# A change to a kernel

A Trainium2 kernel in raw Bass. Each change is traced through the code before it is run; then its result is given, and at the end why.

## The inputs

From the reference program:

~~~python
kernel_name = 'mk_adj_resnorm_d2_adj_r2_0a8c50'
~~~

The reference program's inputs, by name, type and shape:

~~~text
x: float32 [8, 1024, 512]
adj: float32 [8, 1024, 1024]
L0_gnn_mean_relation: float32 [4]
L0_gnn_precision_relation: float32 [4]
L0_gnn_W: float32 [4, 128, 512]
L1_gnn_router_w: float32 [512, 4]
L1_gnn_router_b: float32 [4]
L1_gnn_expert_w: float32 [4, 512, 512]
L1_gnn_bn_gamma: float32 [4, 512]
L1_gnn_bn_beta: float32 [4, 512]
~~~

## The kernel

This version passes the check below. Parts that the changes do not touch are left out, as marked.

~~~python
from contextlib import ExitStack
import concourse.bass as bass
from concourse import mybir
ALU = mybir.AluOpType
ACT = mybir.ActivationFunctionType
F32 = mybir.dt.float32
F16 = mybir.dt.float16
I32 = mybir.dt.int32
AX_X = mybir.AxisListType.X
P = 128
LN_EPS = 1e-5
BN_EPS = 1e-5
# ... lines 13 to 15 left out
ADJ_SCALE = 2.0 ** 10
X1_SCALE = 2.0 ** 8
OUT_EPS = LN_EPS * X1_SCALE ** 2
Z_SCALE = 2.0
W_SCALE = 2.0 ** 8
SOLO = 2
OTHERS = (0, 1, 3)
COLUMN = {0: 0, 1: 1, 3: 2, 2: 3}
ADJ_RING = 3
X_RING = 10
RING = 6
Z_LAG = 10
O_LAG = 14
def wait(eng, sem, value):
    if value > 0:
        eng.wait_ge(sem, value)
def gnn_program(nc, x, adj, mean_rel, prec_rel, w0, router_w, router_b, expert_w, gamma, beta, x1_spill,
                out_spill, w_planes, out):
    NB, NR, D = x.shape
    NK = mean_rel.shape[0]
    E = expert_w.shape[0]
    T = NR // P
    C = D // P
    G = 4
    HALF = NR // 2
    TILES = NB * T
    KW = D // NK
    LAST = TILES + O_LAG + 2
    KEPT = TILES - O_LAG - 1
    assert T == 8 and C == 4 and NK == 4 and HALF == 512 and KW == P and E == 4
    with ExitStack() as ctx:
        def sb(name, shape, dt=F32):
            return ctx.enter_context(nc.sbuf_tensor(name, shape, dt))
        def sem(name):
            return ctx.enter_context(nc.semaphore(name))
        def sems(name, n):
            return [sem(f"{name}{i}") for i in range(n)]
        adj_in = sb("adj_in", [P, ADJ_RING, NR])
# ... lines 54 to 57 left out
        w0T = sb("w0T", [P, 2, C, D], F16)
        x_turn = sb("x_turn", [P, 2, 2, 2, C, P], F16)
        adj_cut = sb("adj_cut", [P, 2, 2, NR], F16)
        wgt = sb("wgt", [P, 2, NK - 1, NR])
        zT = sb("zT", [P, 2, 2, C, HALF], F16)
        o_stage = sb("o_stage", [P, 2, HALF])
        ident = sb("ident", [P, P])
        ones = sb("ones", [1, P])
        ones_h = sb("ones_h", [P, 2], F16)
# ... lines 67 to 73 stand in the diff
        rest = sb("rest", [P, 1])
        y_stat = sb("y_stat", [P, 2, 6])
        y_mv = sb("y_mv", [P, 2, 2, 2])
        neg_mean = sb("neg_mean", [P, 2, 2])
        rstd = sb("rstd", [P, 2, 2])
        o_stat = sb("o_stat", [P, 2, C, 2, 6])
        o_mv = sb("o_mv", [P, NB, C, 2])
# ... lines 81 to 88 left out
        sc_int = sb("sc_int", [1, 2], I32)
        hot_row = sb("hot_row", [1, NB, E])
        hot = sb("hot", [P, NB, E])
        hot_part = sb("hot_part", [P, NB, E])
        gamT = sb("gamT", [P, E, C])
        betT = sb("betT", [P, E, C])
        e_sum = sb("e_sum", [P, E, 2 * C])
# ... lines 96 to 106 stand in the diff
        ps_o = ctx.enter_context(nc.psum_tensor("ps_o", [P, 512], F32))
        ps_s = ctx.enter_context(nc.psum_tensor("ps_s", [P, 512], F32))
        tot = ps_t[:].rearrange("p a n -> p (a n)")
# ... lines 110 to 112 left out
        x1_stored, o_stored = sems("x1_stored", X_RING // 2), sems("o_stored", 2)
        w_landed, w0_landed = sem("w_landed"), sem("w0_landed")
        experts_landed, planes_stored = sems("experts_landed", E), sem("planes_stored")
# ... lines 116 to 130 stand in the diff
        pool_half, pool_var, pool_rstd = sem("pool_half"), sem("pool_var"), sem("pool_rstd")
        pool_as, pool_ah, pool_al = (sem(f"pool_{k}") for k in ("as", "ah", "al"))
        pool_xs, pool_xh, pool_xl = (sem(f"pool_{k}") for k in ("xs", "xh", "xl"))
        pool_neg, pool_x1, pool_1h, pool_1l = (sem(f"pool_{k}") for k in ("neg", "x1", "1h", "1l"))
        o_back, x1_back, y_stored = (sems(name, RING) for name in ("o_back", "x1_back", "y_stored"))
        xT, x_cut = x_turn[:, 0], x_turn[:, 1]
        def flat(tensor, names):
            return tensor.rearrange(f"p {names} -> p ({names})")
        PART = T * D // 2
        wgt_flat = flat(wgt[:], "a k n")
        adjT_flat = flat(adjT[:], "a h t n").bitcast(F32)
        x1p_flat = flat(x1p[:], "a h t n").bitcast(F32)
        zT_flat = flat(zT[:], "a h c n").bitcast(F32)
        def part(whole, i, at=0):
            return whole[:, at + i * PART:at + (i + 1) * PART]
# ... lines 146 to 152 stand in the diff
                   [part(wgt_flat, 0), flat(adj_cut[:], "a h n").bitcast(F32)],
                   [flat(x_turn[:], "s a h c n").bitcast(F32), flat(w0T[:], "a c n").bitcast(F32)],
                   parts(adjT_flat, 2),
                   parts(adjT_flat, 4),
                   [part(x1p_flat, 3), flat(w_sel[:], "a c n").bitcast(F32)]]
        y_areas = [None,
                   parts(adjT_flat, 0),
                   parts(x1p_flat, 0),
                   [part(flat(adj_in[:], "a n"), 0), part(x1p_flat, 2)],
                   parts(adjT_flat, 6),
# ... lines 163 to 169 stand in the diff
        def y_row(i, t):
            return y_buf[i][t // G][:, t % G, :]
        early_in = flat(adjT[:, 1], "h t n").bitcast(F32).rearrange("p (e n) -> p e n", e=E)
        late_in = flat(w_sel[:], "a c n").bitcast(F32)
        plane_buf = [flat(x1p[:, 1], "h t n").rearrange("p (e a n) -> p e a n", e=2, a=2),
                     flat(zT[:], "a h c n").rearrange("p (e a n) -> p e a n", e=2, a=2)]
# ... lines 176 to 186 left out
        def landed(sems_, n):
            return sems_[n % RING], n // RING * 32 + (32 if n % RING else 0)
        END_ROWS = NB * T - G
        def even_rows(j):
            return (j + 1) // 2 if j <= END_ROWS else END_ROWS // 2 + j - END_ROWS
        def is_even(j):
            return j % 2 == 0 or j >= END_ROWS
        def second_bank(u):
            return u > KEPT and u % 2 == 1
        def ps_out(u):
            return ps_t[:, 0, :] if second_bank(u) else ps_o[:]
        def out_unit(u):
            half, k = u % T // G, u % G
# ... lines 200 to 206 stand in the diff
            adj_tiles = adj.rearrange("b (t p) n -> (b t) p n", p=P)
            x_tiles = x.rearrange("b (t p) n -> (b t) p n", p=P)
            x1_pairs = x1_spill.rearrange("b (g t p) n -> (b g) p t n", t=2, p=P)
            def load_adj(m):
                wait(sp, act_solo, m - ADJ_RING + 1)
                sp.dma_start(adj_in[:, m % ADJ_RING, :], adj_tiles[m]).then_inc(adj_landed[m % ADJ_RING], 16)
# ... lines 213 to 218 left out
            def turn_adj(m):
# ... lines 220 to 222 left out
                if t == 0:
                    wait(sp, pe_z, (b - 2) * T + G)
                if t == G:
                    wait(sp, pe_z, (b - 2) * T + T)
                sp.wait_ge(pool_al, m + 1)
                sp.dma_start_transpose(adjT[:, b % 2, :, :, t * P:(t + 1) * P].rearrange("p h t n -> p (h t) n"),
                                       flat(adj_cut[:, m % 2], "h n")).then_inc(adj_turned[m % 2], 16)
            def turn_x(m):
                wait(sp, pe_h, m - 1)
                sp.wait_ge(pool_xl, m + 1)
                sp.dma_start_transpose(xT[:, m % 2].rearrange("p h c n -> p (h c) n"),
                                       flat(x_cut[:, m % 2], "h c n")).then_inc(x_turned[m % 2], 16)
# ... lines 235 to 240 stand in the diff
            load_adj(1)
            load_x(1)
            load_x(2)
# ... lines 244 to 249 left out
            for n in range(LAST):
                b, u = n // T, n - O_LAG
                if n % 2 == 0 and 0 <= n - 4 < TILES - T:
                    pair = (n - 4) // 2
                    sp.wait_ge(pool_x1, 2 * pair + 2)
                    at = 2 * pair % X_RING
# ... lines 256 to 270 left out
                if 0 <= u - 1 < KEPT:
                    half, k = (u - 1) % T // G, (u - 1) % G
                    sp.wait_ge(act_o, u)
                    dst = out_spill.rearrange("b (c p) n -> b c p n", p=P)[(u - 1) // T, k, :, half * HALF:(half + 1) * HALF]
# ... lines 275 to 288 left out
            def fetch_o(n):
                i, b = n % RING, batch_of(n)
                if n == 1:
                    sp.wait_ge(o_stored[0], KEPT // 2 * 16 + 16)
                    sp.wait_ge(dve_ws, NK * (TILES - 1))
                    for half in (slice(0, HALF // 2), slice(HALF // 2, HALF)):
                        sp.dma_start(o_chunk(i, 0)[:, half], out_spill[b, 0:P, half]).then_inc(o_back[i], 16)
                elif 1 < n < NB:
                    if n == 2:
                        sp.wait_ge(pe_h, TILES)
                    elif n == 3:
                        sp.wait_ge(pe_z, TILES - T)
                    elif n == 4:
                        sp.wait_ge(pe_z, TILES)
                    elif n == 5:
                        sp.wait_ge(pe_o, TILES)
                    else:
                        sp.wait_ge(pe_back, (n - RING + 1) * T)
                        wait(sp, *landed(o_back, n - RING))
                    for k in range(2):
                        sp.wait_ge(o_stored[k], (b + 1) * T * 8)
                    for h in range(2):
                        src = out_spill.rearrange("b (h c p) n -> b h p c n", h=2, p=P)[b, h]
# ... lines 312 to 327 stand in the diff
                    sp.wait_ge(act_solo, TILES)
                elif n in (1, 2):
                    sp.wait_ge(pe_z, TILES - T)
                for pair in range(b * G, (b + 1) * G):
                    sp.wait_ge(x1_stored[pair % 5], 16 * (pair // 5 + 1))
                for g in range(2):
# ... lines 334 to 346 stand in the diff
        def _(pool):
            g = nc.gpsimd
            def cut_adj(m):
                tile, cut = adj_in[:, m % ADJ_RING, :], adj_cut[:, m % 2]
                pool.wait_ge(adj_landed[m % ADJ_RING], 16 * (m // ADJ_RING + 1))
                g.tensor_scalar(tile, tile, ADJ_SCALE, 1.0, ALU.mult, ALU.mult).then_inc(pool_as, 1)
                pool.wait_ge(pool_as, m + 1)
                wait(pool, adj_turned[m % 2], 16 * (m // 2))
                g.tensor_scalar(cut[:, 0, :], tile, 1.0, 1.0, ALU.mult, ALU.mult).then_inc(pool_ah, 1)
                pool.wait_ge(pool_ah, m + 1)
                g.tensor_tensor(cut[:, 1, :], tile, cut[:, 0, :], ALU.subtract).then_inc(pool_al, 1)
# ... lines 358 to 366 left out
            def norm_pair(p):
# ... lines 368 to 376 left out
                for m in (2 * p, 2 * p + 1):
                    b, t = m // T, m % T
                    row = x_in[:, m % X_RING, :]
# ... lines 380 to 382 left out
                    if t == 0:
                        wait(pool, pe_z, (b - 1) * T)
                        if b == 1:
                            pool.wait_ge(planes_stored, 16 * E)
                    g.tensor_scalar(x1p[:, b % 2, 0, t, :], row, 1.0, 1.0, ALU.mult, ALU.mult).then_inc(pool_1h, 1)
                    pool.wait_ge(pool_1h, m + 1)
                    g.tensor_tensor(x1p[:, b % 2, 1, t, :], row, x1p[:, b % 2, 0, t, :], ALU.subtract).then_inc(pool_1l, 1)
            g.memset(minus_half[:], -0.5).then_inc(pool_half, 1)
            g.memset(ident[:], 0.0).then_inc(pool_const, 1)
            pool.wait_ge(pool_const, 1)
# ... lines 393 to 398 stand in the diff
            for n in range(TILES + 4):
                if n + 1 < TILES:
                    cut_adj(n + 1)
                if n + 2 < TILES:
# ... lines 403 to 469 stand in the diff
            def weigh_others(n):
                act.wait_ge(act_sq, NK * n + NK - 1)
                w = flat(wgt[:, n % 2], "k n")
                s.activation(w, w, ACT.Exp, scale=-1.0).then_inc(act_w, 1)
            def weigh_solo(n):
                act.wait_ge(act_sq, NK * n + NK)
                wait(act, dve_ws, NK * n - 1)
                s.activation(tot, adj_in[:, n % ADJ_RING, :], ACT.Exp, scale=-1.0).then_inc(act_solo, 1)
            def sum_reciprocal(m):
                act.wait_ge(dve_tot, 3 * m + 3)
                s.activation(tot, tot, ACT.Ln, scale=SUM_SCALE).then_inc(act_ln, 1)
                act.wait_ge(act_ln, m + 1)
                s.activation(tot, tot, ACT.Exp, scale=-1.0).then_inc(act_rec, 1)
            for n in range(LAST):
                if n < TILES:
                    act.wait_ge(pool_as, n + 1)
# ... lines 486 to 492 stand in the diff
                    act.wait_ge(experts_landed[e], 16)
                    s.activation(planes(e)[:, 0, part_], expert_in(e)[:, part_], ACT.Copy, scale=W_SCALE).then_inc(act_whi, 1)
                u = n - Z_LAG - 1
                if 0 <= u < TILES:
                    half, k = u % T // G, u % G
                    act.wait_ge(pe_z, u + 1)
                    if k == 0:
                        wait(act, pe_o, u - G)
                    if u == 0:
                        act.wait_ge(planes_stored, 16 * E)
                    s.activation(zT[:, 0, half, k, :], ps_z[:, u % 2, :], ACT.Copy,
                                 scale=Z_SCALE / (ADJ_SCALE * X1_SCALE)).then_inc(act_z, 1)
                u = n - O_LAG - 1
                if 0 <= u < TILES:
                    k = u % G
                    act.wait_ge(pe_o, u + 1)
                    if u >= KEPT:
                        act.wait_ge(dve_ws, NK * (TILES if u // T == NB - 1 else TILES - 1))
                        for j in range(2):
                            act.wait_ge(adj_turned[j], 16 * TILES // 2)
# ... lines 513 to 524 stand in the diff
                    for c in range(C):
                        act.wait_ge(pe_w0, c + 1)
                        s.activation(w0T[:, 0, c, :], w0_banks[c], ACT.Copy, scale=W0_SCALE).then_inc(act_w0, 1)
# ... lines 528 to 558 stand in the diff
                if n < NB:
                    relu(n, (0, 1))
                if 0 <= n - 2:
                    odd_squares(n - 2, 1)
                if n < NB:
# ... lines 564 to 595 stand in the diff
                    v.scalar_tensor_tensor(out=w0T[:, 1, c, :], in0=w0_banks[c], scalar=W0_SCALE, in1=w0T[:, 0, c, :],
                                           op0=ALU.mult, op1=ALU.subtract).then_inc(dve_w0, 1)
                dve.wait_ge(router_landed, 32)
# ... lines 599 to 602 left out
            done = [0]
            def then(ins):
                done[0] += 1
                ins.then_inc(dve_bn, 1)
                dve.wait_ge(dve_bn, done[0])
            def expert_shares():
                dve.wait_ge(pe_hot, 1)
                then(v.tensor_copy(hot[:], ps_s[:, 64:64 + NB * E].rearrange("p (b e) -> p b e", b=NB)))
                then(v.tensor_reduce(e_cnt[:], hot[:].rearrange("p b e -> p e b"), AX_X, ALU.add))
                then(v.tensor_scalar(e_cnt[:], e_cnt[:], 1.0 / NR, None, ALU.max))
                then(v.reciprocal(e_cnt[:], e_cnt[:]))
                for b in range(NB):
                    last = v.tensor_tensor(hot_part[:, b, :], hot[:, b, :], e_cnt[:], ALU.mult)
                then(last)
# ... lines 617 to 622 stand in the diff
                b = n // T - 1
                if k == 0:
                    dve.wait_ge(pe_score, b + 1)
                    step = v.scalar_tensor_tensor(out=sc, in0=ps_s[0:1, 8:8 + E], scalar=1.0 / (NR * X1_SCALE),
                                                  in1=rb[:], op0=ALU.mult, op1=ALU.add)
                else:
                    dve.wait_ge(dve_routing, 4 * b + k)
                if k == 1:
                    step = v.reduce_max(sc_max[:], sc, AX_X)
# ... lines 632 to 642 left out
            def low_z(u):
                dve.wait_ge(act_z, u + 1)
                half, k = u % T // G, u % G
                v.scalar_tensor_tensor(out=zT[:, 1, half, k, :], in0=ps_z[:, u % 2, :],
                                       scalar=Z_SCALE / (ADJ_SCALE * X1_SCALE), in1=zT[:, 0, half, k, :],
                                       op0=ALU.mult, op1=ALU.subtract).then_inc(dve_z, 1)
            def y_stats(m):
                dve.wait_ge(dve_y, m + 1)
                v.bn_stats(y_stat[:, m % 2, :], x_in[:, m % X_RING, :]).then_inc(dve_stat, 1)
            def y_mean_var(m):
                dve.wait_ge(dve_stat, m + 1)
                wait(dve, pool_x1, m // 2 * 2 - 2)
                v.memset(pad, 0.0)
# ... lines 656 to 663 stand in the diff
                    for c in range(C):
                        last = v.bn_aggr(o_mv[:, b, c, :], o_stat[:, b % 2, c, :, :].rearrange("p h s -> p (h s)"))
                    last.then_inc(dve_omv, 1)
            def row_sums(m):
                dve.wait_ge(act_rec, m + 1)
                for j in range(NK - 1):
                    v.scalar_tensor_tensor(out=wgt[:, m % 2, j, :], in0=wgt[:, m % 2, j, :],
                                           scalar=SUM_SCALE / W0_SCALE, in1=tot, op0=ALU.mult, op1=ALU.mult,
                                           accum_out=wsum[:, m % 2, j:j + 1]).then_inc(dve_ws, 1)
                    route(m + 1, j)
                dve.wait_ge(dve_ws, NK * m + NK - 1)
# ... lines 675 to 679 left out
            def weighted(m):
# ... lines 681 to 683 left out
                row = x_in[:, m % X_RING, :]
                for k in range(NK):
                    f = slice(k * KW, (k + 1) * KW)
                    last = v.scalar_tensor_tensor(out=row[:, f], in0=ps_h[:, m % 2, f],
# ... lines 688 to 698 left out
            for n in range(LAST):
# ... lines 700 to 712 left out
                if n % T == 3 and 0 < n // T <= NB:
# ... lines 714 to 717 left out
                    v.tensor_tensor(sumT[:], sumT[:], ps_s[:, C:2 * C], ALU.add).then_inc(dve_sumT, 1)
# ... lines 719 to 721 left out
                else:
                    for k in range(5):
                        route(n, k)
                if n < TILES:
                    sums(n)
                if n == 0:
# ... lines 728 to 771 stand in the diff
                if j == NB * T - 1:
                    dve.wait_ge(dve_mv2, d)
                v.memset(pad, 0.0)
                v.bn_aggr(r_mv[:, j // T % 4, j % T, :], y_stat[:, d % 2, :]).then_inc(dve_mv2, 1)
            dve.wait_ge(pool_1l, TILES)
            dve.wait_ge(dve_mv, TILES)
            for j in range(NB * T + 2):
                if j < NB * T:
# ... lines 780 to 786 stand in the diff
                    if is_even(j):
                        v.tensor_tensor(row, ps_y[t % 4], row, ALU.add).then_inc(dve_y2, 1)
                    else:
                        v.scalar_tensor_tensor(out=row, in0=ps_y[t % 4], scalar=1.0, in1=row, op0=ALU.mult, op1=ALU.add,
                                               accum_out=r_mv[:, n % 4, t, 0:1]).then_inc(dve_y2, 1)
                if 0 <= j - 1 < NB * T and is_even(j - 1):
# ... lines 793 to 798 stand in the diff
            PRODUCTS = ((0, 0), (0, 1), (1, 0))
            pe.wait_ge(pool_const, 2)
            pe.wait_ge(w0_landed, 16)
            for c in range(C):
                for n in range(NK):
                    last = te.transpose(w0_banks[c][:, n * P:(n + 1) * P], w0_in[:, n, c * P:(c + 1) * P], ident[:])
                last.then_inc(pe_w0, 1)
            pe.wait_ge(dve_w0, C + 2)
            def mean(b, half):
                for c in range(C):
                    for t in range(half * G, (half + 1) * G):
                        for side in range(2):
                            at = half * C + c
                            last = te.matmul(ps_s[:, at:at + 1], x1p[:, b % 2, side, t, c * P:(c + 1) * P], ones_h[:, 0:1],
                                             start=(t % G + side == 0), stop=(t % G == G - 1 and side == 1))
                return last
            def h_product(n):
                pe.wait_ge(x_turned[n % 2], 16 * (n // 2 + 1))
                wait(pe, dve_y, n - 1)
                for c in range(C):
                    for i, (left, right) in enumerate(PRODUCTS):
                        last = te.matmul(ps_h[:, n % 2, :], xT[:, n % 2, left, c, :], w0T[:, right, c, :],
                                         start=(c + i == 0), stop=(c == C - 1 and i == 2))
                last.then_inc(pe_h, 1)
            def z_product(u):
                b, half, k = u // T, u % T // G, u % G
# ... lines 825 to 830 left out
                for t in range(T):
                    for i, (left, right) in enumerate(PRODUCTS):
                        last = te.matmul(ps_z[:, u % 2, :], x1p[:, b % 2, left, t, k * P:(k + 1) * P],
# ... lines 834 to 836 left out
            def o_product(u):
                half, k = u % T // G, u % G
# ... lines 839 to 845 left out
                for c in range(C):
                    for i, (left, right) in enumerate(PRODUCTS):
                        last = te.matmul(ps_out(u), w_sel[:, left, c, k * P:(k + 1) * P], zT[:, right, half, c, :],
                                         start=(c + i == 0), stop=(c == C - 1 and i == 2))
                last.then_inc(pe_o, 1)
            for n in range(LAST):
                if n % T == 4 and 0 < n // T <= NB:
                    b = n // T - 1
                    pe.wait_ge(dve_sumT, 2 * b + 2)
                    for c in range(C):
                        last = te.matmul(ps_s[0:1, 8:8 + E], sumT[:, c:c + 1], rw[:, c, :],
# ... lines 857 to 868 left out
                if n % T == 6 and 0 <= n - 6 < TILES:
                    b = n // T
                    pe.wait_ge(pool_1l, b * T + G)
                    wait(pe, dve_route, b)
                    mean(b, 0)
# ... lines 874 to 882 stand in the diff
                                            ident[:])
                    last.then_inc(pe_back, 1)
_INS = ['x', 'adj', 'L0_gnn_mean_relation', 'L0_gnn_precision_relation', 'L0_gnn_W', 'L1_gnn_router_w',
        'L1_gnn_router_b', 'L1_gnn_expert_w', 'L1_gnn_bn_gamma', 'L1_gnn_bn_beta']
def kernel(**inputs):
# ... lines 888 to 897 left out
    nb, rows, width = inputs['x'].shape
    x1_spill = nc.dram_tensor("x1_spill", (nb, rows, width), F32, kind="Internal").ap()
    out_spill = nc.dram_tensor("out_spill", (nb, width, rows), F32, kind="Internal").ap()
# ... lines 901 to 906 left out
~~~

## The check

Each version is built for the chip and then run in the instruction-level simulator with its race detector on. The run must end, and the outputs must be finite and agree with the reference within bounds. A version can fail by a data race, a semaphore race, a deadlock, NaN or inf, wrong values, a read of memory that it has not written, or a refusal by the build. The simulator fills memory that was never written with NaN and refuses most reads of bytes that still belong to an earlier tile.

## Change 1, to the kernel above

~~~diff
--- before.py
+++ after.py
@@ -67,7 +67,7 @@
         neg_mu = sb("neg_mu", [P, NK])
         two_var = sb("two_var", [P, NK])
         root = sb("root", [P, NK])
-        root_sq = sb("root_sq", [P, NK])
+        spread_of = sb("spread_of", [P, NK])
         eps = sb("eps", [P, 3])
         minus_half = sb("minus_half", [P, T])
         wsum = sb("wsum", [P, 2, NK])
@@ -96,11 +96,10 @@
         e_cnt = sb("e_cnt", [P, E])
         e_sq = sb("e_sq", [P, E, C])
         e_lnv = sb("e_lnv", [P, E, C])
-        e_scale = sb("e_scale", [P, E, C])
-        e_bias = sb("e_bias", [P, E, C])
-        b_scale = sb("b_scale", [P, NB, C])
-        b_bias = sb("b_bias", [P, NB, C])
-        eps_bn, pad = (eps[:, k:k + 1] for k in range(2))
+        e_part = sb("e_part", [P, E, 2 * C])
+        e_sb = sb("e_sb", [P, E, 2 * C])
+        b_sb = sb("b_sb", [P, NB, 2 * C])
+        eps_bn, eps_out, pad = (eps[:, k:k + 1] for k in range(3))
         ps_t = ctx.enter_context(nc.psum_tensor("ps_t", [P, 2, 512], F32))
         ps_z = ctx.enter_context(nc.psum_tensor("ps_z", [P, 2, 512], F32))
         ps_h = ctx.enter_context(nc.psum_tensor("ps_h", [P, 2, 512], F32))
@@ -116,15 +115,17 @@
         gauss_landed, router_landed, bn_landed = sem("gauss_landed"), sem("router_landed"), sem("bn_landed")
         pe_h, pe_z, pe_o = (sem(f"pe_{k}") for k in ("h", "z", "o"))
         pe_mean, pe_score, pe_w0, pe_hot, pe_back = (sem(f"pe_{k}") for k in ("mean", "score", "w0", "hot", "back"))
-        act_root, act_sq, act_w, act_solo = (sem(f"act_{k}") for k in ("root", "sq", "w", "solo"))
+        act_sq, act_w, act_solo = (sem(f"act_{k}") for k in ("sq", "w", "solo"))
         act_ln, act_rec, act_z, act_o = (sem(f"act_{k}") for k in ("ln", "rec", "z", "o"))
         act_w0 = sem("act_w0")
         act_bn, act_relu, act_ssq, act_out = (sem(f"act_{k}") for k in ("bn", "relu", "ssq", "out"))
-        pool_odd, pool_even, pool_std, pool_out = (sem(f"pool_{k}") for k in ("odd", "even", "std", "out"))
+        pool_small, pool_std, pool_out = (sem(f"pool_{k}") for k in ("small", "std", "out"))
+        act_last, dve_out = sem("act_last"), sem("dve_out")
         dve_tot, dve_ws, dve_rest, dve_y, dve_stat, dve_mv = (
             sem(f"dve_{k}") for k in ("tot", "ws", "rest", "y", "stat", "mv"))
         dve_z, dve_ostat, dve_omv, dve_sumT = (sem(f"dve_{k}") for k in ("z", "ostat", "omv", "sumT"))
-        dve_routing, dve_route, dve_alpha, dve_const = (sem(f"dve_{k}") for k in ("routing", "route", "alpha", "const"))
+        dve_routing, dve_route = sem("dve_routing"), sem("dve_route")
+        pool_alpha, pool_gauss = sem("pool_alpha"), sem("pool_gauss")
         dve_w0, dve_wlo, dve_bn = sem("dve_w0"), sem("dve_wlo"), sem("dve_bn")
         dve_y2, dve_stat2, dve_mv2 = (sem(f"dve_{k}") for k in ("y2", "stat2", "mv2"))
         act_whi, pool_const, pool_nmr = sem("act_whi"), sem("pool_const"), sem("pool_nmr")
@@ -146,7 +147,7 @@
         def parts(whole, i):
             return [part(whole, i), part(whole, i + 1)]
         r_mv = adj_in[:, 2, 0:8 * T].rearrange("p (i t s) -> p i t s", i=4, s=2)
-        r_neg, r_std, r_nmr = (adj_in[:, 2, k * 4 * T:(k + 1) * 4 * T].rearrange("p (i t) -> p i t", i=4) for k in (2, 3, 4))
+        r_std, r_nmr = (adj_in[:, 2, k * 4 * T:(k + 1) * 4 * T].rearrange("p (i t) -> p i t", i=4) for k in (2, 3))
         FIRST_KEPT = (TILES - T) % X_RING
         assert FIRST_KEPT + G == X_RING
         o_areas = [parts(wgt_flat, 1),
@@ -163,7 +164,7 @@
                    parts(zT_flat, 0)]
         o_buf = [[h.rearrange("p (c n) -> p c n", c=C // 2) for h in o] for o in o_areas]
         y_buf = [[x_in[:, FIRST_KEPT:X_RING, :], x_in[:, 0:G, :]]] + [
-            [h.rearrange("p (t n) -> p t n", t=G) for h in y] for y in y_areas[1:]]
+            [h.rearrange("p (t n) -> p t n", t=G) for h in y] for y in y_areas[1:] + o_areas[2:4]]
         bn_a = o_stage[:, 1, 0:2 * NB * C * E]
         def o_chunk(i, k):
             return o_buf[i][k // 2][:, k % 2, :]
@@ -200,7 +201,7 @@
             if u >= KEPT:
                 return o_chunk(0 if u // T == NB - 1 else 1, k)[:, half * HALF:(half + 1) * HALF]
             return o_stage[:, k % 2, :]
-        BN_VAR, BN_DONE = 12, 19
+        BN_VAR, BN_DONE, BN_ALL = 16, 21, 23
         block = ctx.enter_context(nc.Block())
         @block.sync
         def _(sp):
@@ -235,6 +236,7 @@
             def load_expert(e):
                 sp.dma_start(expert_in(e).rearrange("p (c k) -> p c k", c=C),
                              expert_w.rearrange("e (c p) k -> e p c k", p=P)[e]).then_inc(experts_landed[e], 16)
+            sp.dma_start(two_var[:], prec_rel.rearrange("(o k) -> o k", o=1).broadcast_to([P, NK])).then_inc(gauss_landed, 16)
             load_adj(0)
             load_x(0)
             sp.dma_start(w0_in, w0.rearrange("n o d -> o n d")).then_inc(w0_landed, 16)
@@ -312,16 +314,18 @@
                         sp.dma_start(o_buf[i][h], src).then_inc(o_back[i], 16)
             def store_y(n):
                 for g in range(2):
-                    sp.wait_ge(pool_out, min(n * T + (g + 1) * G, (NB - 2) * T + G + (n == NB - 1) * (G + g * 2)))
-                    if n >= NB - 2 and g == 1:
-                        sp.wait_ge(act_out, G if n == NB - 2 else G + 2)
+                    if n < NB - 2 or g == 0:
+                        sp.wait_ge(pool_out, n * T + (g + 1) * G - (G if n == NB - 1 else 0))
+                    elif n == NB - 2:
+                        sp.wait_ge(act_out, G)
+                    else:
+                        sp.wait_ge(dve_out, G)
                     dst = out.rearrange("b (g t p) n -> b g p t n", g=2, p=P)[batch_of(n), g]
-                    sp.dma_start(dst, y_buf[n % RING][g]).then_inc(y_stored[n % RING], 16)
+                    sp.dma_start(dst, y_buf[n][g]).then_inc(y_stored[n % RING], 16)
             def fetch_x1(n):
                 i, b = n % RING, batch_of(n)
                 if n >= RING:
-                    sp.wait_ge(y_stored[i], 32)
-                    wait(sp, *landed(x1_back, n - RING))
+                    sp.wait_ge(pe_back, (n - RING + 3) * T)
                 elif n == 5:
                     sp.wait_ge(pe_o, TILES)
                 elif n == 3:
@@ -334,13 +338,20 @@
                     if n == 3 and g == 1:
                         sp.wait_ge(pe_z, TILES)
                     src = x1_spill.rearrange("b (g t p) n -> b g p t n", g=2, p=P)[b, g]
-                    sp.dma_start(y_buf[i][g], src).then_inc(x1_back[i], 16)
-            for n in range(NB + RING):
+                    sp.dma_start(y_buf[n][g], src).then_inc(x1_back[i], 16)
+            for n in range(RING):
                 fetch_o(n)
-                if 0 <= n - RING < NB:
-                    store_y(n - RING)
-                if 0 < n < NB:
+                if n > 0:
                     fetch_x1(n)
+            fetch_o(6)
+            store_y(0)
+            fetch_o(7)
+            store_y(1)
+            fetch_x1(6)
+            store_y(2)
+            fetch_x1(7)
+            for n in range(3, NB):
+                store_y(n)
             for i in range(RING):
                 sp.wait_ge(y_stored[i], len(range(i, NB, RING)) * 32)
         @block.gpsimd
@@ -393,6 +404,17 @@
             g.affine_select(out=ident[:], in_=ident[:], compare_op=ALU.not_equal, fill=1.0, base=0,
                             pattern=[[-1, P]], channel_multiplier=1).then_inc(pool_const, 1)
             g.iota(iota_i[:], pattern=[[1, E]], base=0, channel_multiplier=0).then_inc(pool_const, 1)
+            pool.wait_ge(gauss_landed, 32)
+            pool.wait_ge(pool_half, 1)
+            g.tensor_tensor(two_var[:], two_var[:], two_var[:], ALU.mult).then_inc(pool_alpha, 1)
+            pool.wait_ge(pool_alpha, 1)
+            g.tensor_scalar(two_var[:], two_var[:], 1e-14, 2.0, ALU.add, ALU.mult).then_inc(pool_alpha, 1)
+            pool.wait_ge(pool_alpha, 2)
+            g.tensor_tensor(root[:], two_var[:], minus_half[:, 0:NK], ALU.pow).then_inc(pool_alpha, 1)
+            g.tensor_scalar(neg_mu[:], neg_mu[:], -1.0, 1.0, ALU.mult, ALU.mult).then_inc(pool_alpha, 1)
+            pool.wait_ge(pool_alpha, 4)
+            g.tensor_scalar(spread_of[:], root[:], 1.0 / ADJ_SCALE, 1.0, ALU.mult, ALU.mult).then_inc(pool_gauss, 1)
+            g.tensor_tensor(neg_mu[:], neg_mu[:], root[:], ALU.mult).then_inc(pool_gauss, 1)
             cut_adj(0)
             cut_x(0)
             cut_x(1)
@@ -403,67 +425,50 @@
                     cut_x(n + 2)
                 if n % 2 == 1 and 0 <= n - 3 < TILES:
                     norm_pair((n - 3) // 2)
-            def odd_means(n, h):
-                rows = slice(h * G + 1, h * G + G, 2)
-                pool.wait_ge(dve_y2, n * T + h * G + G)
-                g.tensor_scalar(r_neg[:, n % 4, rows], r_mv[:, n % 4, rows, 0], -1.0 / D, 1.0,
-                                ALU.mult, ALU.mult).then_inc(pool_odd, 1)
             smalls = [0, 0]
             def inverse_std(n, first, last):
                 at, even, odd = n % 4, slice(first, last, 2), slice(first + 1, last, 2)
-                if n * T + first == END_ROWS:
-                    even, odd = slice(first, last), None
                 pool.wait_ge(dve_mv2, even_rows(n * T + last))
-                g.tensor_scalar(r_neg[:, at, even], r_mv[:, at, even, 0], -1.0, 1.0, ALU.mult, ALU.mult).then_inc(pool_even, 1)
-                g.tensor_scalar(r_std[:, at, even], r_mv[:, at, even, 1], 1.0, OUT_EPS, ALU.mult, ALU.add).then_inc(pool_even, 1)
-                smalls[0] += 2
-                if odd:
-                    pool.wait_ge(act_ssq, n * T + last - even_rows(n * T + last))
-                    g.tensor_scalar(r_std[:, at, odd], r_mv[:, at, odd, 1], 1.0 / D, OUT_EPS, ALU.mult, ALU.add).then_inc(pool_even, 1)
-                    smalls[0] += 1
-                pool.wait_ge(pool_even, smalls[0])
+                g.tensor_scalar(r_std[:, at, even], r_mv[:, at, even, 1], 1.0, OUT_EPS, ALU.mult, ALU.add).then_inc(pool_small, 1)
+                pool.wait_ge(act_ssq, n * G + last // 2)
+                g.tensor_scalar(r_std[:, at, odd], r_mv[:, at, odd, 1], float(D) ** -3, OUT_EPS, ALU.mult, ALU.add).then_inc(pool_small, 1)
+                g.tensor_scalar(r_mv[:, at, odd, 0], r_mv[:, at, odd, 0], 1.0 / D, 1.0, ALU.mult, ALU.mult).then_inc(pool_small, 1)
+                smalls[0] += 3
+                pool.wait_ge(pool_small, smalls[0])
                 g.tensor_tensor(r_std[:, at, first:last], r_std[:, at, first:last], minus_half[:, 0:last - first],
                                 ALU.pow).then_inc(pool_std, 1)
                 smalls[1] += 1
                 pool.wait_ge(pool_std, smalls[1])
             def minus_mean_over_std(n, first, last):
-                rows = slice(first, last)
-                g.tensor_tensor(r_nmr[:, n % 4, rows], r_neg[:, n % 4, rows], r_std[:, n % 4, rows], ALU.mult).then_inc(pool_nmr, 1)
+                at, rows = n % 4, slice(first, last)
+                g.tensor_tensor(r_nmr[:, at, rows], r_mv[:, at, rows, 0], r_std[:, at, rows], ALU.mult).then_inc(pool_nmr, 1)
+                pool.wait_ge(pool_nmr, 1)
+                g.tensor_scalar(r_nmr[:, at, rows], r_nmr[:, at, rows], -1.0, 1.0, ALU.mult, ALU.mult).then_inc(pool_nmr, 1)
             def norm_rows(n, rows):
                 for t in rows:
-                    row = y_row(n % RING, t)
-                    g.tensor_scalar(row, row, r_neg[:, n % 4, t:t + 1], r_std[:, n % 4, t:t + 1],
-                                    ALU.add, ALU.mult).then_inc(pool_out, 1)
+                    row = y_row(n, t)
+                    g.tensor_scalar(row, row, r_mv[:, n % 4, t, 0:1], r_std[:, n % 4, t:t + 1],
+                                    ALU.subtract, ALU.mult).then_inc(pool_out, 1)
             for n in range(NB):
-                odd_means(n, 0)
-                if n > 0:
-                    inverse_std(n - 1, 0, T)
-                    if n == NB - 1:
-                        minus_mean_over_std(n - 1, G, T)
-                    norm_rows(n - 1, range(0, G))
-                if n < NB - 1:
-                    odd_means(n, 1)
+                if n in (0, NB - 1):
+                    inverse_std(n, 0, G)
+                    norm_rows(n, range(0, G))
+                if n == 0:
+                    inverse_std(n, G, T)
+                    norm_rows(n, range(G, T))
                 if 0 < n < NB - 1:
-                    norm_rows(n - 1, range(G, T))
-            inverse_std(NB - 1, 0, G)
-            norm_rows(NB - 1, range(0, G))
-            inverse_std(NB - 1, G, T)
-            minus_mean_over_std(NB - 1, T - 2, T)
-            norm_rows(NB - 1, range(G, T - 2))
+                    inverse_std(n, 0, T)
+                    if n == NB - 2:
+                        minus_mean_over_std(n, G, T)
+                    norm_rows(n, range(0, G if n == NB - 2 else T))
         @block.scalar
         def _(act):
             s = nc.scalar
-            act.dma_start(two_var[:], prec_rel.rearrange("(o k) -> o k", o=1).broadcast_to([P, NK])).then_inc(gauss_landed, 16)
             act.dma_start(neg_mu[:], mean_rel.rearrange("(o k) -> o k", o=1).broadcast_to([P, NK])).then_inc(gauss_landed, 16)
             s.preload_act_table_set("natural_log_exp_and_others")
-            act.wait_ge(dve_alpha, 2)
-            s.activation(root_sq[:], two_var[:], ACT.Ln).then_inc(act_root, 1)
-            act.wait_ge(act_root, 1)
-            s.activation(root[:], root_sq[:], ACT.Exp, scale=-0.5).then_inc(act_root, 1)
-            act.wait_ge(dve_const, 3)
             spread = [act.alloc_register(f"spread{k}") for k in range(NK)]
-            for k in range(NK):
-                act.reg_load(spread[k], root_sq[0:1, k:k + 1].bitcast(I32))
+            def load_spread(k):
+                act.reg_load(spread[k], spread_of[0:1, k:k + 1].bitcast(I32))
             def square(n, k, to):
                 s.activation(to, adj_in[:, n % ADJ_RING, :], ACT.Square, bias=neg_mu[:, k:k + 1],
                              scale=spread[k]).then_inc(act_sq, 1)
@@ -486,7 +491,11 @@
                     wait(act, dve_ws, NK * (n - 1))
                     if n == 1:
                         act.wait_ge(pe_w0, C)
+                    if n == 0:
+                        act.wait_ge(pool_gauss, 2)
                     for j, k in enumerate(OTHERS):
+                        if n == 0:
+                            load_spread(k)
                         square(n, k, wgt[:, n % 2, j, :])
                 if 1 <= n <= 2 * E:
                     e, part_ = expert_half(n - 1)
@@ -513,12 +522,14 @@
                     else:
                         wait(act, o_stored[k % 2], u // 2 * 16)
                         wait(act, dve_ostat, u - 1)
-                    s.activation(out_unit(u), ps_out(u), ACT.Copy, scale=1.0 / (Z_SCALE * W_SCALE)).then_inc(act_o, 1)
+                    s.activation(out_unit(u), ps_out(u), ACT.Copy).then_inc(act_o, 1)
                 if 0 <= n - 1 < TILES:
                     sum_reciprocal(n - 1)
                 if n < TILES:
                     weigh_others(n)
                     act.wait_ge(pool_al, n + 1)
+                    if n == 0:
+                        load_spread(SOLO)
                     square(n, SOLO, adj_in[:, n % ADJ_RING, :])
                     weigh_solo(n)
                 if n == 0:
@@ -528,31 +539,33 @@
             act.wait_ge(dve_bn, BN_VAR)
             s.activation(e_lnv[:], e_sq[:], ACT.Ln, bias=eps_bn).then_inc(act_bn, 1)
             act.wait_ge(act_bn, 1)
-            s.activation(e_scale[:], e_lnv[:], ACT.Exp, scale=-0.5).then_inc(act_bn, 1)
+            s.activation(e_sb[:, :, 0:C], e_lnv[:], ACT.Exp, scale=-0.5).then_inc(act_bn, 1)
             act.wait_ge(dve_bn, BN_DONE)
             def relu(n, chunks):
                 i, b = n % RING, batch_of(n)
+                if n == 1:
+                    act.wait_ge(dve_bn, BN_ALL)
                 if chunks[0] == 0:
                     wait(act, act_o, TILES if n < 2 else 0)
                     wait(act, *landed(o_back, n))
                 pieces = [slice(0, NR)]
                 if n == 0:
                     chunks = range(C) if chunks[0] == 0 else ()
-                    pieces = [slice(0, HALF), slice(HALF, NR)]
+                    pieces = [slice(0, P), slice(P, HALF), slice(HALF, NR)]
                 for piece in pieces:
                     for k in chunks:
                         s.activation(o_chunk(i, k)[:, piece], o_chunk(i, k)[:, piece], ACT.Relu,
-                                     bias=b_bias[:, b, k:k + 1], scale=b_scale[:, b, k:k + 1]).then_inc(act_relu, 1)
+                                     bias=b_sb[:, b, C + k:C + k + 1], scale=b_sb[:, b, k:k + 1]).then_inc(act_relu, 1)
             def odd_squares(n, h):
-                act.wait_ge(pool_odd, 2 * n + h + 1)
                 for t in (h * G + 1, h * G + 3):
                     k = n * G + t // 2
+                    act.wait_ge(dve_y2, n * T + t + 1)
                     wait(act, act_ssq, k - 1)
-                    s.activation(ps_z[:, k % 2, :], y_row(n % RING, t), ACT.Square, bias=r_neg[:, n % 4, t:t + 1],
-                                 accum_out=r_mv[:, n % 4, t, 1:2]).then_inc(act_ssq, 1)
+                    s.activation(ps_z[:, k % 2, :], y_row(n, t), ACT.Square, bias=r_mv[:, n % 4, t, 0:1],
+                                 scale=-float(D), accum_out=r_mv[:, n % 4, t, 1:2]).then_inc(act_ssq, 1)
             def norm(n, rows):
                 for t in rows:
-                    row = y_row(n % RING, t)
+                    row = y_row(n, t)
                     s.activation(row, row, ACT.Identity, bias=r_nmr[:, n % 4, t:t + 1],
                                  scale=r_std[:, n % 4, t:t + 1]).then_inc(act_out, 1)
             for n in range(NB + 1):
@@ -564,32 +577,19 @@
                     relu(n, (2, 3))
                 if 0 <= n - 1:
                     odd_squares(n - 1, 0)
-            act.wait_ge(pool_nmr, 1)
+            act.wait_ge(pool_nmr, 2)
             norm(NB - 2, range(G, T))
-            act.wait_ge(pool_nmr, 2)
-            norm(NB - 1, range(T - 2, T))
+            act.wait_ge(dve_mv2, even_rows(NB * T))
+            s.activation(r_nmr[:, 3, G:T], r_mv[:, 3, G:T, 1], ACT.Ln, bias=eps_out).then_inc(act_last, 1)
+            act.wait_ge(act_last, 1)
+            s.activation(r_std[:, 3, G:T], r_nmr[:, 3, G:T], ACT.Exp, scale=-0.5).then_inc(act_last, 1)
         @block.vector
         def _(dve):
             v = nc.vector
             v.memset(ones[:], 1.0)
             v.memset(ones_h[:], 1.0)
-            v.memset(eps_bn, BN_EPS)
-            dve.wait_ge(gauss_landed, 32)
-            v.tensor_tensor(two_var[:], two_var[:], two_var[:], ALU.mult).then_inc(dve_alpha, 1)
-            dve.wait_ge(dve_alpha, 1)
-            v.tensor_scalar(two_var[:], two_var[:], 1e-14, 2.0, ALU.add, ALU.mult).then_inc(dve_alpha, 1)
-            dve.wait_ge(act_root, 2)
-            v.tensor_tensor(root_sq[:], root[:], root[:], ALU.mult).then_inc(dve_alpha, 1)
-            dve.wait_ge(dve_alpha, 3)
-            v.tensor_tensor(root_sq[:], root_sq[:], two_var[:], ALU.mult).then_inc(dve_alpha, 1)
-            dve.wait_ge(dve_alpha, 4)
-            v.tensor_scalar(root_sq[:], root_sq[:], -0.5, 1.5, ALU.mult, ALU.add).then_inc(dve_alpha, 1)
-            dve.wait_ge(dve_alpha, 5)
-            v.tensor_tensor(root[:], root[:], root_sq[:], ALU.mult).then_inc(dve_const, 1)
-            dve.wait_ge(dve_const, 1)
-            v.scalar_tensor_tensor(out=neg_mu[:], in0=neg_mu[:], scalar=-1.0, in1=root[:],
-                                   op0=ALU.mult, op1=ALU.mult).then_inc(dve_const, 1)
-            v.tensor_scalar(root_sq[:], root[:], 1.0 / ADJ_SCALE, None, ALU.mult).then_inc(dve_const, 1)
+            v.memset(eps_bn, BN_EPS * (Z_SCALE * W_SCALE) ** 2)
+            v.memset(eps_out, OUT_EPS)
             def split_w0():
                 for c in range(C):
                     dve.wait_ge(act_w0, c + 1)
@@ -617,6 +617,21 @@
                 dve.wait_ge(bn_landed, 16 * 2 * C)
                 v.tensor_scalar(betT[:], betT[:], X1_SCALE, None, ALU.mult)
                 then(v.tensor_scalar(gamT[:], gamT[:], X1_SCALE, None, ALU.mult))
+            def expert_partial():
+                older = NB - 1
+                dve.wait_ge(dve_omv, older)
+                dve.wait_ge(o_stored[1], KEPT // 2 * 16)
+                mean, square = o_mv[:, 0:older, :, 0], bn_a[:, 0:older * C].rearrange("p (b c) -> p b c", b=older)
+                then(v.tensor_tensor(square, mean, mean, ALU.mult))
+                then(v.tensor_tensor(o_mv[:, 0:older, :, 1], o_mv[:, 0:older, :, 1], square, ALU.add))
+                for e in range(E):
+                    prod = bn_a[:, e * older * C * 2:(e + 1) * older * C * 2].rearrange("p (k b) -> p k b", b=older)
+                    last = v.tensor_tensor(prod, o_mv[:, 0:older].rearrange("p b c s -> p (c s) b"),
+                                           hot_part[:, 0:older, e].rearrange("p (o b) -> p o b", o=1)
+                                           .broadcast_to([P, 2 * C, older]), ALU.mult)
+                then(last)
+                then(v.tensor_reduce(e_part[:].rearrange("p e k -> p (e k)"),
+                                     bn_a[:, 0:older * 2 * C * E].rearrange("p (k b) -> p k b", b=older), AX_X, ALU.add))
             def route(n, k):
                 if n % T != 4 or not 0 < n // T <= NB:
                     return
@@ -656,8 +671,11 @@
                 v.bn_aggr(y_mv[:, m // 2 % 2, m % 2, :], y_stat[:, m % 2, :]).then_inc(dve_mv, 1)
             def o_stats(u):
                 b, half, k = u // T, u % T // G, u % G
-                dve.wait_ge(act_o, u + 1)
-                v.bn_stats(o_stat[:, b % 2, k, half, :], out_unit(u)).then_inc(dve_ostat, 1)
+                if u == TILES - 1:
+                    dve.wait_ge(pe_o, u + 1)
+                else:
+                    dve.wait_ge(act_o, u + 1)
+                v.bn_stats(o_stat[:, b % 2, k, half, :], ps_out(u) if u == TILES - 1 else out_unit(u)).then_inc(dve_ostat, 1)
                 if half == 1 and k == 3:
                     dve.wait_ge(dve_ostat, u + 1)
                     v.memset(pad, 0.0)
@@ -728,44 +746,43 @@
                     split_w0()
                 if n == TILES + 6:
                     expert_shares()
+                if n == TILES + 7:
+                    expert_partial()
             dve.wait_ge(dve_omv, NB)
-            dve.wait_ge(o_stored[1], KEPT // 2 * 16)
-            mean = o_mv[:, :, :, 0]
-            then(v.tensor_tensor(bn_a[:, 0:NB * C].rearrange("p (b c) -> p b c", b=NB), mean, mean, ALU.mult))
-            then(v.tensor_tensor(o_mv[:, :, :, 1], o_mv[:, :, :, 1],
-                                 bn_a[:, 0:NB * C].rearrange("p (b c) -> p b c", b=NB), ALU.add))
-            for e in range(E):
-                prod = bn_a[:, e * NB * C * 2:(e + 1) * NB * C * 2].rearrange("p (k b) -> p k b", b=NB)
-                last = v.tensor_tensor(prod, o_mv[:].rearrange("p b c s -> p (c s) b"),
-                                       hot_part[:, :, e].rearrange("p (o b) -> p o b", o=1).broadcast_to([P, 2 * C, NB]),
-                                       ALU.mult)
-            then(last)
-            then(v.tensor_reduce(e_sum[:].rearrange("p e k -> p (e k)"), bn_a.rearrange("p (k b) -> p k b", b=NB),
-                                 AX_X, ALU.add))
+            newest = o_mv[:, NB - 1]
+            then(v.tensor_tensor(bn_a[:, 0:C], newest[:, :, 0], newest[:, :, 0], ALU.mult))
+            then(v.tensor_tensor(newest[:, :, 1], newest[:, :, 1], bn_a[:, 0:C], ALU.add))
+            then(v.tensor_tensor(e_sum[:], flat(newest, "c s").rearrange("p (o k) -> p o k", o=1).broadcast_to([P, E, 2 * C]),
+                                 hot_part[:, NB - 1, :].rearrange("p (e o) -> p e o", o=1).broadcast_to([P, E, 2 * C]),
+                                 ALU.mult))
+            then(v.tensor_tensor(e_sum[:], e_sum[:], e_part[:], ALU.add))
             e_mean = e_sum[:].rearrange("p e (c s) -> p e c s", s=2)[:, :, :, 0]
             e_msq = e_sum[:].rearrange("p e (c s) -> p e c s", s=2)[:, :, :, 1]
-            then(v.tensor_tensor(e_bias[:], e_mean, e_mean, ALU.mult))
-            then(v.tensor_tensor(e_sq[:], e_msq, e_bias[:], ALU.subtract))
+            e_scale, e_bias = e_sb[:, :, 0:C], e_sb[:, :, C:2 * C]
+            then(v.tensor_tensor(e_bias, e_mean, e_mean, ALU.mult))
+            then(v.tensor_tensor(e_sq[:], e_msq, e_bias, ALU.subtract))
             assert done[0] == BN_VAR
             dve.wait_ge(act_bn, 2)
-            then(v.tensor_tensor(e_scale[:], e_scale[:], gamT[:], ALU.mult))
-            then(v.tensor_tensor(e_bias[:], e_mean, e_scale[:], ALU.mult))
-            then(v.tensor_tensor(e_bias[:], betT[:], e_bias[:], ALU.subtract))
-            for e_val, b_val in ((e_scale, b_scale), (e_bias, b_bias)):
-                for c in range(C):
-                    last = v.tensor_tensor(bn_a[:, c * NB * E:(c + 1) * NB * E].rearrange("p (b e) -> p b e", b=NB),
-                                           hot[:], e_val[:, :, c].rearrange("p (o e) -> p o e", o=1)
-                                           .broadcast_to([P, NB, E]), ALU.mult)
-                then(last)
-                then(v.tensor_reduce(b_val[:].rearrange("p b c -> p c b"),
-                                     bn_a[:, 0:C * NB * E].rearrange("p (c b e) -> p c b e", c=C, b=NB),
-                                     AX_X, ALU.add))
+            then(v.tensor_tensor(e_scale, e_scale, gamT[:], ALU.mult))
+            then(v.tensor_tensor(e_bias, e_mean, e_scale, ALU.mult))
+            then(v.tensor_tensor(e_bias, betT[:], e_bias, ALU.subtract))
+            def batch_shares(first, last):
+                count = last - first
+                prod = bn_a[:, 0:count * 2 * C * E].rearrange("p (b k e) -> p b k e", k=2 * C, e=E)
+                of_expert = e_sb[:].rearrange("p e k -> p k e").rearrange("p (o k) e -> p o k e", o=1)
+                of_batch = hot[:, first:last, :].rearrange("p b (o e) -> p b o e", o=1)
+                then(v.tensor_tensor(prod, of_expert.broadcast_to([P, count, 2 * C, E]),
+                                     of_batch.broadcast_to([P, count, 2 * C, E]), ALU.mult))
+                then(v.tensor_reduce(b_sb[:, first:last, :], prod, AX_X, ALU.add))
+            batch_shares(NB - 1, NB)
             assert done[0] == BN_DONE
+            batch_shares(0, NB - 1)
+            assert done[0] == BN_ALL
             def tail_stats(j):
                 d = even_rows(j)
                 dve.wait_ge(dve_y2, j + 1)
                 wait(dve, dve_mv2, d - 1)
-                v.bn_stats(y_stat[:, d % 2, :], y_row(j // T % RING, j % T)).then_inc(dve_stat2, 1)
+                v.bn_stats(y_stat[:, d % 2, :], y_row(j // T, j % T)).then_inc(dve_stat2, 1)
             def tail_mean_var(j):
                 d = even_rows(j)
                 dve.wait_ge(dve_stat2, d + 1)
@@ -780,7 +797,7 @@
                     n, t = j // T, j % T
                     if t == 0:
                         wait(dve, *landed(x1_back, n))
-                    row = y_row(n % RING, t)
+                    row = y_row(n, t)
                     if t == 0:
                         wait(dve, pool_out, (n - 3) * T)
                     dve.wait_ge(pe_back, j + 1)
@@ -793,6 +810,10 @@
                     tail_stats(j - 1)
                 if 0 <= j - 2 and is_even(j - 2):
                     tail_mean_var(j - 2)
+            dve.wait_ge(act_last, 2)
+            for t in range(G, T):
+                row = y_row(NB - 1, t)
+                v.tensor_scalar(row, row, r_mv[:, 3, t, 0:1], r_std[:, 3, t:t + 1], ALU.subtract, ALU.mult).then_inc(dve_out, 1)
         @block.tensor
         def _(pe):
             te = nc.tensor
@@ -874,9 +895,11 @@
             for n in range(NB):
                 for t in range(T):
                     if t == 0:
-                        pe.wait_ge(act_relu, C if n == 0 else C * n + 2 * C)
-                    if n == 0 and t == T // 2:
+                        pe.wait_ge(act_relu, C if n == 0 else C * n + 3 * C)
+                    if n == 0 and t == 1:
                         pe.wait_ge(act_relu, 2 * C)
+                    if n == 0 and t == G:
+                        pe.wait_ge(act_relu, 3 * C)
                     wait(pe, dve_y2, n * T + t - 3)
                     for c in range(C):
                         last = te.transpose(ps_y[t % 4][:, c * P:(c + 1) * P], o_chunk(n % RING, c)[:, t * P:(t + 1) * P],
~~~

### Trace

1. Hunks in order.
- `root_sq` becomes `spread_of`. `e_scale`, `e_bias`, `b_scale`, `b_bias` become `e_part`, `e_sb`, `b_sb`. `eps` now yields three columns.
- Semaphores: `pool_small`, `act_last`, `dve_out`, `pool_alpha`, `pool_gauss` arrive; `pool_odd`, `pool_even`, `act_root`, `dve_alpha`, `dve_const` leave.
- `r_neg` goes; `r_std`, `r_nmr` move; `y_buf` gains `o_areas[2:4]`; the BN counts change.
- SP: the precision load, the `store_y` waits, the `fetch_x1` waits and a new tail order.
- Pool: the Gaussian constants, `inverse_std`, `norm_rows`.
- ACT: register loads, an unscaled copy of `ps_out(u)`, relu pieces, `odd_squares`, a final Ln/Exp.
- DVE: `expert_partial`, `o_stats` of the last unit, the BN tail, the final normalisation.
- PE: `act_relu` thresholds.

2. Gaussian constants. Both loads increment `gauss_landed`, one from SP and one from ACT, and `pool.wait_ge(gauss_landed, 32)` needs both totals. `pool_alpha` counts square 1, scale 2, pow 3, negate 4, and `pool.wait_ge(pool_alpha, 4)` precedes both `pool_gauss` writes. ACT waits for `pool_gauss` 2 before the first `load_spread(k)`. SOLO is loaded at n == 0 before its square. Each register has a writer before use.

3. Small areas in `adj_in` slot 2: `r_mv` is 0:64, `r_std` 64:96, `r_nmr` 96:128, against 1024 floats. The y area made of `part(flat(adj_in), 0)` has 2048 floats, exactly slots 0 and 1. No overlap.

4. Are `y_buf[6]` and `y_buf[7]` free? The SP sequence names indices up to 7, so NB is 8. They are `o_areas[2]` (`x_turn`, `w0T`, 2048 floats each) and `o_areas[3]` (`adjT` parts 2 and 3). Their tenants are o batches 2 and 3. `sp.wait_ge(pe_back, (n - RING + 3) * T)` gives 24 for n=6 and 32 for n=7, when PE has read those batches. The lost `landed(x1_back, n - RING)` wait matters only for `x1_back[1]`. `pe_back` 32 implies `dve_y2` 28, so DVE has passed its wait of batch 1, and the new value 64 is separate.

5. Can SP block itself? `fetch_o(6)` waits `pe_back` 8, `store_y(0)` waits `pool_out` 4 and 8, `fetch_o(7)` waits 16, `store_y(1)` waits 12 and 16. Batch 1 squares finish in ACT trip 3, after `relu(3, (0, 1))`, whose data was fetched in the first loop. `store_y(4)` needs trip 6, whose `fetch_o(6)` precedes it. No cycle.

6. `pool_out` by batch: 8 each for 0 to 5 (48), 4 for batch 6 (52), 4 for batch 7 (56). `store_y(6)` g=0 waits 52, g=1 waits `act_out` 4. `store_y(7)` g=0 waits 56+4-4=56, g=1 waits `dve_out` 4. All are reached.

7. Odd-row squares: `scale=-float(D)` with bias S gives D²(y-mean)², and the sum is D³ var, undone by `float(D) ** -3`. ACT waits `dve_y2` n*T+t+1, the row itself. Pool rescales `r_mv[..., 0]` only after `act_ssq`: first trip 2, then 4, middle batch 3 16, batch 7 30; ACT issues 30. `even_rows(60)` is 30 and the total 34. ACT's Ln waits 34, and its `r_std[:, 3, G:T]` write follows Pool's batch 3 reads through DVE's `pool_out` 32 wait at batch 7. The final DVE scaling waits `act_last` 2.

8. BN counts: `expert_shares` 6, `expert_partial` 10, newest batch 14, `e_bias` 15, `e_sq` 16 = `BN_VAR`; three more 19, `batch_shares` 21 = `BN_DONE`, 23 = `BN_ALL`. `expert_partial` ends trip 71. The DVE call of `o_stats` is left out, but unit 63 must be done by trip 79, so unit 55 falls by trip 71 and `dve_omv` 7 is due. `bn_a` holds 224 of 256 floats; `o_stage[:, 1]` is released by `o_stored[1]` 384. `batch_shares` has three free dimensions, [7, 8, 4]; the Trainium skill gives tensor_tensor three 3-D patterns.

9. Does the unscaled output stay consistent? Means and deviations grow by 512 together, and `BN_EPS * (Z_SCALE * W_SCALE) ** 2` matches. `e_sb[:, :, 0:C]` is written by ACT after count 16 and used by DVE after `act_bn` 2. Values agree.

10. Relu of n=0 has three pieces of C instructions. PE waits C, 2C at t=1, 3C at t=4, then C*n+3C. Column ranges 0:128, 128:512, 512:1024 match.

11. The last o unit, u=63. KEPT is 49, so `second_bank(63)` holds and `ps_out(63)` is `ps_t[:, 0, :]`. ACT runs `s.activation(out_unit(u), ps_out(u), ACT.Copy)` after `pe_o` 64. DVE formerly waited `act_o` 64 and read SBUF. It now runs `dve.wait_ge(pe_o, u + 1)`, then `v.bn_stats(..., ps_out(u) ...)`. Does another wait order the pair? DVE's earlier `o_stats(62)` needs `act_o` 63, which only places ACT's copy 62 before. ACT's printed waits for unit 63 are `dve_ws` and `adj_turned`, long met. `act_o` 64 is waited by ACT's relu, and `dve_ostat` 64 comes after the DVE read. Nothing printed orders the two.

12. Both read all 128 partitions of one bank. The Trainium skill's PSUM page counts a ScalarE read with a VectorE read of one bank and quadrant as a collision, measured on every execute, with wrong data for the readers. Both are released by the same increment, so overlap is the normal schedule. Left-out lines 513 to 519 might hold another ACT wait.

13. Weighing. The buffer reuse, counts, scaling and shapes close. The one place left open is bank 0 of `ps_t` at u=63, read by ACT and DVE with no order. Two reads alter no bytes, so a detector looking only at writes would accept it; a bank-conflict check would not. The forecast is an unordered PSUM bank conflict, with a pass as the close alternative.

Verdict before the run: it fails with a data race (chance of passing: 46 in 100).

### Result

The version failed with a data race.

~~~text
PsumBankConflict: PSUM bank conflict (core 0): Activation READ(ps_t) and the earlier DVE READ(ps_t) both use PSUM bank 0, partitions 0-31, and nothing orders them: the earlier instruction is DVE instruction #1226 and engine Activation is only synchronized with DVE instructions through #1221.
Prior Instruction I-6627 : DVE BNStats wait:S[pe_o]>=64 out=[dt.float32@o_stat_set+90:[[96, 128], [1, 6]]] in=[dt.float32@ps_t_set:[[1024, 128], [1, 512]]]  update:S[dve_ostat]++1
Current Instruction I-4198 : ACT Activation wait:S[adj_turned1]>=512 out=[dt.float32@wgt_set+5632:[[6144, 128], [1, 512]]] in=[dt.float32@ps_t_set:[[1024, 128], [1, 512]], 0, 1, 0] func=ActivationFunctionType.Copy  update:S[act_o]++1
~~~

## Trying a fix

Steps 11 and 12 found this: DVE BNStats on `pe_o` 64 and ACT's Copy both read bank 0 of `ps_t`, Activation being synchronized only through DVE #1221, short of #1226. ACT must wait for `dve_ostat` 64, which keeps the early statistics.

~~~diff
--- before.py
+++ after.py
@@ -523,4 +523,6 @@
                         wait(act, o_stored[k % 2], u // 2 * 16)
                         wait(act, dve_ostat, u - 1)
+                    if u == TILES - 1:
+                        act.wait_ge(dve_ostat, TILES)
                     s.activation(out_unit(u), ps_out(u), ACT.Copy).then_inc(act_o, 1)
                 if 0 <= n - 1 < TILES:
~~~

`dve_ostat` reaches 64 only when DVE's read of unit 63 is complete, so ACT's read of the bank follows it. The new risk is a deadlock: DVE needs `pe_o` 64 and earlier ACT counts such as `act_o` 63 for that read, none after ACT's copy 63 on printed lines. A left-out DVE wait or a later fault in the rewritten tail could still show, but a pass is the likelier result. Chance of passing: 82 in 100.

The patched version passed the check.

The run confirms that the order closes the conflict and that the changed counts hold together in the simulator; the patched version was not run on a chip. It is a cure: DVE still reads unit 63 from PSUM on `pe_o` without first waiting for ACT's copy. What it gives up is the overlap of that copy with the read. The printed code shows no other place that needs the same wait.

## Why change 1 failed

The deciding rule is the message's, and the Trainium skill's PSUM page agrees: two engines on one bank and quadrant must be ordered, reads against reads included. A run on the chip could raise the error and read wrong data if the two overlap (this pair not run).

Before the change, DVE waited `act_o` 64 and read the SBUF copy `out_unit(u)`. It did not touch the bank that ACT copied from.

The trace in hindsight. Step 11 decided it, and step 12 applied the right rule. The counts `pool_out` 56, `act_ssq` 30, `even_rows` 34, `dve_bn` 16, 21 and 23, and `x1_back[1]` 64 hold on recount.

One remark in step 12 is false: lines 513 to 519 are not left out. The hunk at old line 513 prints them, and they hold no further ACT wait that applies at u = 63.

Step 8 placed unit 55 by inference, since the DVE call is left out. Step 13 left open whether the checker counts two reads; the message reports READ against READ. The trace named no second fault, and the patched version passed with the one wait added.

To carry over. When a statistic is moved from an SBUF copy to the PSUM bank that another engine is copying, check that a semaphore still orders the two readers. A shared wait on the producer does not, and unordered reads of one bank and quadrant by two engines also conflict.
